# A change to a kernel

A Trainium2 kernel in raw Bass. Each change is traced through the code before it is run; then its result is given, and at the end why.

## The inputs

The reference program's inputs, by name, type and shape:

~~~text
x: float32 [4096, 128]
adj: int32 [4096, 4096]
L0_gnn_Wq: float32 [128, 128]
L0_gnn_Wk: float32 [128, 128]
L0_ffn_Wg: float32 [128, 8]
L0_ffn_bg: float32 [8]
L0_ffn_bias: float32 [8]
L0_ffn_W1: float32 [8, 128, 256]
L0_ffn_b1: float32 [8, 256]
L0_ffn_W2: float32 [8, 256, 128]
L0_ffn_b2: float32 [8, 128]
~~~

## The kernel

This version passes the check below. Parts that the changes do not touch are left out, as marked.

~~~python
from contextlib import ExitStack
import concourse.bass as bass
from concourse import mybir
F32 = mybir.dt.float32
F16 = mybir.dt.float16
BF16 = mybir.dt.bfloat16
I32 = mybir.dt.int32
ALU = mybir.AluOpType
ACT = mybir.ActivationFunctionType
AX_X = mybir.AxisListType.X
P = 128
SUB = 4
PAIR = 2
AHEAD = 4
# ... lines 15 to 17 left out
W_SCALE = 64.0
# ... lines 19 to 22 left out
def gnn_moe_layer(nc, x, adj, Wq, Wk, Wg, bg, bias, W1, b1, W2, b2, out):
    N, D = x.shape
    E_N, _, F = W1.shape
    T = N // P
    CH = SUB * P
    C = N // CH
    SW = PAIR * P
    S = N // SW
    QS = 4
    QW = QS * SW
    NQ = N // QW
    FB = F // P
    B = E_N * FB
# ... lines 36 to 41 stand in the diff
        def sb(name, shape, dt):
            return ctx.enter_context(nc.sbuf_tensor(name, shape, dt))
        def ps(name, shape, dt):
            return ctx.enter_context(nc.psum_tensor(name, shape, dt))
        def sem(name):
            return ctx.enter_context(nc.semaphore(name))
        base = sb("base", [P, T, D], F32)
        xn = sb("xn", [P, T, D], F32)
        xa = sb("xa", [P, T, D + 1], F16)
        xl = sb("xl", [P, T, D], BF16)
        kqh = sb("kqh", [P, 2, N], F16)
        kql = sb("kql", [P, 2, N], BF16)
        adj_in = sb("adj_in", [P, 2, SUB, QW], I32)
        noedge = sb("noedge", [P, RING, SUB, SW], BF16)
        e_f = sb("e_f", [P, 2, PAIR * CH], F32)
        e_h = sb("e_h", [P, 2, PAIR * CH], F16)
        e_l = sb("e_l", [P, 2, PAIR * CH], BF16)
        w1h = sb("w1h", [P, E_N * F], F16)
        w1l = sb("w1l", [P, E_N * F], BF16)
# ... lines 61 to 67 stand in the diff
        wg = sb("wg", [P, E_N], F32)
        wgh = sb("wgh", [P, E_N], F16)
        wgl = sb("wgl", [P, E_N], BF16)
# ... lines 71 to 79 stand in the diff
        ident_h = sb("ident_h", [P, P], F16)
        ident_b = sb("ident_b", [P, P], BF16)
        mask_i = sb("mask_i", [P, P], BF16)
# ... lines 83 to 85 left out
        mv = sb("mv", [P, T, 2], F32)
        veps = sb("veps", [P, T], F32)
        rstd = sb("rstd", [P, T], F32)
        xc = sb("xc", [P, 2, SUB, D], F32)
        xth = sb("xth", [P, 2, CH], F16)
        xtl = sb("xtl", [P, 2, CH], BF16)
        ss = sb("ss", [P, 2, SUB * 2], F32)
        rn = sb("rn", [P, 2, SUB * 2], F32)
        den = sb("den", [P, 2, SUB], F32)
# ... lines 95 to 101 left out
        kn, kch, kcl = e_f, e_h, e_l
        sq = noedge[:, AHEAD:].rearrange("p (u r) s j -> p u (r s j)", u=2).bitcast(F32)
        h_f = w1_in[:, 0:2 * CH].rearrange("p (u n) -> p u n", u=2)
        h_h = w1_in[:, 2 * CH:3 * CH].bitcast(F16).rearrange("p (u n) -> p u n", u=2)
        h_l = w1_in[:, 3 * CH:4 * CH].bitcast(BF16).rearrange("p (u n) -> p u n", u=2)
        x2h, x2l = kqh[:, 0, :], kql[:, 0, :]
        ps_s = ps("ps_s", [P, 2, PAIR * CH], F32)
        ps_o = ps("ps_o", [P, SUB, 2 * P], F32)
        ps_z = ps("ps_z", [P, CH], F32)
        ps_y = ps("ps_y", [P, SUB, D], F32)
        kq_rows = [ps_s[:, 0, :], ps_o[:].rearrange("p s d -> p (s d)")]
        y_of = [ps_y[:], ps_o[:, 0:2, :].rearrange("p s (h d) -> p (s h) d", d=D)]
        x_in = [sem(f"x_in{i}") for i in range(4)]
        w_in = sem("w_in")
        wff_in = sem("wff_in")
        adj_s = [sem("adj_in0"), sem("adj_in1")]
        b2_moved = sem("b2_moved")
        out_s = sem("out_s")
        k_set = sem("k_set")
        k_ok = sem("k_ok")
# ... lines 122 to 127 stand in the diff
        xc_ok = sem("xc_ok")
        xa_ok = sem("xa_ok")
        xn_ok = sem("xn_ok")
        xl_ok = sem("xl_ok")
        xt_ps = sem("xt_ps")
        xth_ok = sem("xth_ok")
        xtl_ok = sem("xtl_ok")
        kq_ps = sem("kq_ps")
        sq_ok = sem("sq_ok")
        ss_ok = sem("ss_ok")
        rn_ok = sem("rn_ok")
        kn_ok = sem("kn_ok")
        kch_ok = sem("kch_ok")
        kcl_ok = sem("kcl_ok")
        kt_ps = sem("kt_ps")
        kth_ok = sem("kth_ok")
        ktl_ok = sem("ktl_ok")
        conv = sem("conv")
        s_ps = sem("s_ps")
        e_ok = sem("e_ok")
        eh_ok = sem("eh_ok")
        el_ok = sem("el_ok")
        pv = sem("pv")
# ... lines 151 to 157 left out
        g_ps = sem("g_ps")
        g_rd = sem("g_rd")
        g_d = sem("g_d")
        g_e = sem("g_e")
        z_ps = sem("z_ps")
        h_ok = sem("h_ok")
        hh_ok = sem("hh_ok")
        hl_ok = sem("hl_ok")
        y_ps = sem("y_ps")
        done = sem("done")
# ... lines 168 to 173 stand in the diff
            for n in range(lo, 1):
                turn(n, n % 2)
            with eng.Fori(1, C - 4, 2) as n1:
                for k in range(2):
                    turn(n1 + k, 1 - k)
            for n in range(C - 3, C + 1):
                turn(n, n % 2)
# ... lines 181 to 187 left out
        def _(sp):
            for i in range(4):
                n = T // 4
                sp.dma_start(base[:, i * n:(i + 1) * n, :],
                             x.rearrange("(i t p) d -> i p t d", i=4, p=P)[i]).then_inc(x_in[i], 16)
# ... lines 193 to 199 stand in the diff
                load_adj(0, q)
            with sp.Fori(1, C) as c:
                for q in range(NQ):
                    sp.wait_ge(conv, c * S + QS * (q - 1))
                    load_adj(c, q)
            with sp.Fori(0, C) as c:
                sp.wait_ge(done, c + 1)
                sp.dma_start(out.rearrange("(c s p) d -> c p s d", s=SUB, p=P)[c],
                             base[:, bass.ds(c * SUB, SUB), :]).then_inc(out_s, 16)
            sp.wait_ge(out_s, 16 * C)
        @block.gpsimd
        def _(pool):
# ... lines 212 to 218 stand in the diff
                                        pattern=[[-1, P]], channel_multiplier=1).then_inc(k_ok, 1)
            nc.gpsimd.affine_select(out=least[:], in_=least[:], compare_op=ALU.is_ge, fill=0.0, base=0,
                                    pattern=[[-1, E_N], [1, E_N]], channel_multiplier=0).then_inc(k_ok, 1)
            for i in range(4):
                pool.wait_ge(st_ok, i + 1)
                r = slice(i * T // 4, (i + 1) * T // 4)
                nc.gpsimd.tensor_tensor(rstd[:, r], veps[:, r], half[:, r], ALU.pow).then_inc(rs_ok, 1)
            def turn(n, u):
                if exists(n + 2):
                    pool.wait_ge(xa_ok, n + 3)
                    t = bass.ds((n + 2) * SUB, SUB)
                    nc.gpsimd.tensor_tensor(xl[:, t, :], xc[:, u], xa[:, t, 0:D], ALU.subtract).then_inc(xl_ok, 1)
# ... lines 231 to 237 stand in the diff
        @block.scalar
        def _(act):
# ... lines 240 to 296 stand in the diff
            def gate(c):
                act.wait_ge(g_d, c + 1)
                A.activation(pe_[:], lg[:], ACT.Exp).then_inc(g_e, 1)
# ... lines 300 to 336 stand in the diff
            pe.wait_ge(k_ok, 5)
            pe.wait_ge(w_in, 7 * 16)
            for k in range(2):
# ... lines 340 to 374 stand in the diff
                pe.wait_ge(conv, n + 1)
                p = n & (S - 1)
                ch = bass.ds(((n >> (S.bit_length() - 1)) & (C - 1)) * CH, CH)
                for b in range(PAIR):
                    o = ps_s[:, u, b * CH:(b + 1) * CH]
                    j = bass.ds(p * SW + b * P, P)
                    for s in range(SUB):
                        M.matmul(o[:, s * P:(s + 1) * P],
# ... lines 383 to 386 left out
                    mm = M.matmul(o, kql[:, 1, j], kqh[:, 0, ch], start=False, stop=True, skip_group_check=True)
                mm.then_inc(s_ps, 1)
            def attend(n, p, u):
                pe.wait_ge(el_ok, n + 1)
                for b in range(PAIR):
                    j = p * PAIR + b
                    for s in range(SUB):
                        w = slice(b * CH + s * P, b * CH + (s + 1) * P)
                        M.matmul(ps_o[:, s, 0:D + 1], e_h[:, u, w], tile(xa, j), start=False, stop=False,
                                 skip_group_check=True)
                        M.matmul(ps_o[:, s, 0:D], e_h[:, u, w], tile(xl, j), start=False, stop=False,
                                 skip_group_check=True)
                        mm = M.matmul(ps_o[:, s, 0:D + 1], e_l[:, u, w], tile(xa, j), start=False, stop=True,
                                      skip_group_check=True)
                mm.then_inc(pv, 1)
            def hidden(m, c, p, dst):
                ch = bass.ds(c * CH, CH)
                f = bass.ds(p * P, P)
# ... lines 405 to 421 stand in the diff
                pe.wait_ge(l2_x, c + 1)
                for s in range(SUB):
                    mm = M.transpose(ps_z[:, s * P:(s + 1) * P], xc[:, 0, s, :], ident[:])
                mm.then_inc(t_ps, 1)
            def gate(c):
                pe.wait_ge(t_l, c + 1)
                for s in range(SUB):
                    o = ps_z[:, s * E_N:(s + 1) * E_N]
                    i = bass.ds(c * CH + s * P, P)
                    M.matmul(o, x2h[:, i], wgh[:], start=True, stop=False)
                    M.matmul(o, x2h[:, i], wgl[:], start=False, stop=False)
                    mm = M.matmul(o, x2l[:, i], wgh[:], start=False, stop=True)
                mm.then_inc(g_ps, 1)
            def clear():
# ... lines 436 to 441 stand in the diff
                if not ffn:
                    def turn(p0, first=False):
                        for k in range(QS):
                            n = c * S + p0 + k
                            pe.wait_ge(e_ok, n + 1)
                            scores(n + 2, k % 2)
                            if first and k == 0:
                                if c > 0:
                                    pe.wait_ge(o_free, c)
                                clear()
                            attend(n, p0 + k, k % 2)
                    turn(0, first=True)
                    for lo, hi, prepare in ((QS, MID, transposes), (MID, LATE, gate), (LATE, S, None)):
                        with pe.Fori(lo, hi - QS + 1, QS) as p0:
                            turn(p0)
# ... lines 457 to 459 left out
                for p in range(S):
                    u, n, m = p % 2, c * S + p, (c - LAG) * B + p
                    if p == MID:
                        pe.wait_ge(t_l, c)
                    elif p == LATE:
                        pe.wait_ge(g_rd, c)
                    hidden(m, c - LAG, p, ps_z[:])
                    if not (last and p >= S - 2):
                        pe.wait_ge(e_ok, n + 1)
                        scores(n + 2, u)
                    if p == 0:
                        pe.wait_ge(o_free, c)
                        clear()
                    elif p == MID - 1:
                        pe.wait_ge(h_ok, m + 1)
                        transposes(c - 1)
# ... lines 476 to 518 stand in the diff
            q_rows = T // 4
            def stats(i):
                dve.wait_ge(x_in[i], 16)
                for t in range(i * q_rows, (i + 1) * q_rows):
                    V.bn_stats(st[:, t, :], base[:, t, :])
                dve.drain()
                for t in range(i * q_rows, (i + 1) * q_rows):
                    V.bn_aggr(mv[:, t, :], st[:, t, :])
                dve.drain()
                r = slice(i * q_rows, (i + 1) * q_rows)
                V.tensor_scalar(veps[:, r], mv[:, r, 1], LN_EPS, None, ALU.add).then_inc(st_ok, 1)
            def turn(n, u):
                if exists(n):
                    dve.wait_ge(rn_ok, n + 1)
                    V.scalar_tensor_tensor(kn[:, u].rearrange("p (a d) -> p a d", d=D),
# ... lines 534 to 579 stand in the diff
                V.tensor_scalar(noedge[:, bass.ds(n & (RING - 1), 1)].rearrange("p a s j -> p (a s) j"),
                                adj_in[:, b, :, q * SW:(q + 1) * SW], 0, None, ALU.is_le).then_inc(conv, 1)
            def low(n, u):
                dve.wait_ge(eh_ok, n + 1)
                V.tensor_tensor(e_l[:, u], e_f[:, u], e_h[:, u], ALU.subtract).then_inc(el_ok, 1)
            def hidden(m, u):
                dve.wait_ge(hh_ok, m + 1)
                V.tensor_tensor(h_l[:, u], h_f[:, u], h_h[:, u], ALU.subtract).then_inc(hl_ok, 1)
            def gather(m, c, e, y=ps_y):
                dve.wait_ge(y_ps, m + 1)
                for s in range(SUB):
                    V.scalar_tensor_tensor(tile(base, c * SUB + s), y[:, s, :],
                                           cw[:, bass.ds(c & 1, 1), s, bass.ds(e, 1)].rearrange("p a e -> p (a e)"),
                                           tile(base, c * SUB + s), ALU.mult, ALU.add)
                dve.drain()
# ... lines 595 to 614 stand in the diff
                                           ALU.mult, ALU.add)
                dve.drain()
            def second_stats(c):
                for s in range(SUB):
                    V.bn_stats(st[:, s, :], tile(base, c * SUB + s))
                dve.drain()
                for s in range(SUB):
                    V.bn_aggr(mv[:, s, :], st[:, s, :])
                dve.drain()
                V.tensor_scalar(veps[:, 0:SUB], mv[:, 0:SUB, 1], LN_EPS, None, ALU.add).then_inc(l2_st, 1)
            def normalise(c):
                dve.wait_ge(l2_rs, c + 1)
                for s in range(SUB):
                    V.tensor_scalar(xc[:, 0, s, :], tile(base, c * SUB + s), mv[:, s, 0:1], rstd[:, s:s + 1],
                                    ALU.subtract, ALU.mult)
                dve.drain().then_inc(l2_x, 1)
            def transposed(c):
                dve.wait_ge(t_h, c + 1)
                ch = bass.ds(c * CH, CH)
                V.tensor_tensor(x2l[:, ch], ps_z[:], x2h[:, ch], ALU.subtract).then_inc(t_l, 1)
            def read_gate(c):
                dve.wait_ge(g_ps, c + 1)
                V.scalar_tensor_tensor(lg[:], ps_z[:, 0:SUB * E_N].rearrange("p (s e) -> p s e", e=E_N),
                                       1.0 / W_SCALE, gb[:, 0:1, :].broadcast_to([P, SUB, E_N]),
                                       ALU.mult, ALU.add).then_inc(g_rd, 1)
                dve.drain()
            def rank_gate(c):
                V.tensor_tensor(lg[:], lg[:], gb[:, 1:2, :].broadcast_to([P, SUB, E_N]), ALU.add)
                dve.drain()
                for s in range(SUB):
                    V.tensor_tensor(diff[:, s], lg[:, s:s + 1, :].broadcast_to([P, E_N, E_N]),
                                    lg[:, s, :].unsqueeze(2).broadcast_to([P, E_N, E_N]), ALU.subtract)
                V.tensor_reduce(top[:, 0], lg[:], AX_X, ALU.max)
                dve.drain()
                for s in range(SUB):
                    V.tensor_tensor(diff[:, s], diff[:, s], least[:], ALU.is_ge)
                V.tensor_tensor(lg[:], lg[:], top[:, 0].unsqueeze(2).broadcast_to([P, SUB, E_N]),
                                ALU.subtract).then_inc(g_d, 1)
                dve.drain()
                V.tensor_reduce(rank[:], diff[:], AX_X, ALU.add)
                dve.drain()
            def weigh(c):
                dve.wait_ge(g_e, c + 1)
                V.scalar_tensor_tensor(rank[:], rank[:], 2.0, pe_[:], ALU.is_lt, ALU.mult)
                dve.drain()
                V.tensor_reduce(top[:, 0], rank[:], AX_X, ALU.add)
                dve.drain()
                V.reciprocal(top[:, 1], top[:, 0])
                dve.drain()
# ... lines 664 to 666 left out
                dve.drain()
# ... lines 668 to 672 left out
            def b2_part(i):
                if i == 0:
                    V.tensor_scalar(b2_in[:, 0, :], b2_in[:, 0, :], W_SCALE, None, ALU.mult)
                    dve.drain()
                V.tensor_copy(b2_s[:, i, :], b2_in[:, i, :]).then_inc(b2_ok, 1)
                if i < 2:
# ... lines 679 to 684 stand in the diff
                    u, n, m = p % 2, c * S + p, (c - LAG) * B + p
                    q, k = p // QS + 1, p % QS
                    if ffn:
                        hidden(m, u)
                    if prep and p == MID - 1:
                        transposed(c - 1)
                    if prep and p == LATE - 1:
# ... lines 692 to 696 left out
                    if not (last and p == S - 1):
                        if prep or p > 0:
                            dve.wait_ge(pv, n)
                        low(n + 1, 1 - u)
                    if p == S - 1:
                        finish(c)
                    if ffn and u == 1:
# ... lines 704 to 754 stand in the diff
def kernel(**inputs):
    import numpy as _np
# ... lines 757 to 772 left out
~~~

## The check

Each version is built for the chip and then run in the instruction-level simulator with its race detector on. The run must end, and the outputs must be finite and agree with the reference within bounds. A version can fail by a data race, a semaphore race, a deadlock, NaN or inf, wrong values, a read of memory that it has not written, or a refusal by the build. The simulator fills memory that was never written with NaN and refuses most reads of bytes that still belong to an earlier tile. The race detector takes semaphore waits and drains, with what follows from them, as order. Queue order serves between TensorE's matmuls and transposes, except in the row-tile case below; on another engine it does not order a compute instruction's write after an earlier compute instruction's read, whatever the distance. It also counts as data races, when nothing orders them, two engines on one PSUM bank and 32-partition quadrant, reads included; two matmuls from different row tiles of one tiling mode into one bank and quadrant; and two Pool instructions in which different Q7 cores both read or both write the same 16 partitions, the cores being counted from each operand's start partition. A wait on an engine's compute instruction covers its earlier compute instructions. Most reads of SBUF or PSUM bytes last written under another tensor's name are refused, padding included.

## Change 1, to the kernel above

~~~diff
--- before.py
+++ after.py
@@ -36,6 +36,7 @@
     LAG = 2
     MID, LATE = S // 2, 3 * S // 4
     PREP = 4
+    PIECES = 8
     SC = 1.0 / (UNIT_SCALE * UNIT_SCALE)
     assert B == S and D == P and FB == PAIR
     with ExitStack() as ctx:
@@ -61,7 +62,7 @@
         w2h = sb("w2h", [P, B * D], F16)
         w2l = sb("w2l", [P, B * D], BF16)
         w1_in = sb("w1_in", [P, E_N * F], F32)
-        w2_in = adj_in[:, 1, 0:2, :].bitcast(F32).rearrange("p s n -> p (s n)")
+        w2_in = sb("w2_in", [P, B * D], F32)
         wkq_in = sb("wkq_in", [P, 2, D], F32)
         wkqh = sb("wkqh", [P, 2 * D], F16)
         wkql = sb("wkql", [P, 2 * D], BF16)
@@ -71,9 +72,9 @@
         gb = sb("gb", [P, 2, E_N], F32)
         b1_in = sb("b1_in", [B, P], F32)
         b1c = sb("b1c", [P, B], F32)
-        b2_in = sb("b2_in", [1, 3, E_N * D], F32)
-        b2_s = sb("b2_s", [1, 3, E_N * D], BF16)
-        b2_p = sb("b2_p", [3, E_N * D], BF16)
+        b2_in = sb("b2_in", [E_N, 3, D], F32)
+        b2_s = sb("b2_s", [E_N, 3, D], BF16)
+        b2_p = sb("b2_p", [3, E_N, D], BF16)
         ones3 = sb("ones3", [3, P], BF16)
         zero1 = sb("zero1", [1, 2 * D], F16)
         ident = sb("ident", [P, P], F32)
@@ -122,6 +123,7 @@
         wt_ps = sem("wt_ps")
         w_h = sem("w_h")
         w_l = sem("w_l")
+        wff_h = sem("wff_h")
         b2_ok = sem("b2_ok")
         st_ok = sem("st_ok")
         rs_ok = sem("rs_ok")
@@ -168,6 +170,10 @@
         block = ctx.enter_context(nc.Block())
         def tile(m, t):
             return m[:, bass.ds(t, 1), :].rearrange("p a d -> p (a d)")
+        def piece(i, parts):
+            k, n = divmod(i, PIECES // 2)
+            w = E_N * F // (PIECES // 2)
+            return parts[k], (w1_in, w2_in)[k], slice(n * w, (n + 1) * w)
         def exists(n):
             return not isinstance(n, int) or 0 <= n < C
         def turns(eng, lo, turn):
@@ -193,7 +199,7 @@
             rows = adj.rearrange("(c s p) (q w) -> c q p s w", s=SUB, p=P, w=QW)
             def load_adj(c, q):
                 sp.dma_start(adj_in[:, q % 2], rows[c, q]).then_inc(adj_s[q % 2], 16)
-            sp.wait_ge(w_l, 3)
+            sp.wait_ge(wff_in, 32)
             for q in range(NQ):
                 if q >= 2:
                     sp.wait_ge(conv, QS * (q - 1))
@@ -212,7 +218,7 @@
             for m, v in ((ident, 0.0), (ident_h, 0.0), (ident_b, 0.0), (mask_i, 0.0), (half, -0.5),
                          (least, LEAST), (ones3, 1.0), (zero1, 0.0)):
                 nc.gpsimd.memset(m[:], v).then_inc(k_set, 1)
-            nc.gpsimd.memset(xa[:, :, D:D + 1], 1.0).then_inc(k_set, 1)
+            nc.gpsimd.memset(xa[:, :, D:D + 1], 2.0).then_inc(k_set, 1)
             pool.wait_ge(k_set, 9)
             for m, v in ((ident, 1.0), (ident_h, 1.0), (ident_b, 1.0), (mask_i, MASK)):
                 nc.gpsimd.affine_select(out=m[:], in_=m[:], compare_op=ALU.not_equal, fill=v, base=0,
@@ -231,7 +237,10 @@
                 if exists(n + 1):
                     pool.wait_ge(ss_ok, n + 2)
                     nc.gpsimd.tensor_tensor(rn[:, 1 - u], ss[:, 1 - u], half[:, 0:2 * SUB], ALU.pow).then_inc(rn_ok, 1)
-            turns(pool, -2, turn)
+                if exists(n):
+                    pool.wait_ge(kch_ok, n + 1)
+                    nc.gpsimd.tensor_tensor(kcl[:, u], kn[:, u], kch[:, u], ALU.subtract).then_inc(kcl_ok, 1)
+            turns(pool, -3, turn)
             with pool.Fori(0, C) as c:
                 pool.wait_ge(l2_st, c + 1)
                 nc.gpsimd.tensor_tensor(rstd[:, 0:SUB], veps[:, 0:SUB], half[:, 0:SUB], ALU.pow).then_inc(l2_rs, 1)
@@ -240,57 +249,56 @@
             A = nc.scalar
             for dst, src in ((wkq_in[:, 0, :], Wk), (wkq_in[:, 1, :], Wq),
                              (b1_in[:], b1.rearrange("e (b f) -> (e b) f", f=P)), (wg[:], Wg),
-                             (b2_in[:, 0, :], b2.rearrange("(a e) d -> a (e d)", a=1)),
+                             (b2_in[:, 0, :], b2),
                              (gb[:, 0, :], bg.rearrange("(a e) -> a e", a=1).broadcast_to([P, E_N])),
                              (gb[:, 1, :], bias.rearrange("(a e) -> a e", a=1).broadcast_to([P, E_N]))):
                 act.dma_start(dst, src).then_inc(w_in, 16)
             act.dma_start(w1_in[:].rearrange("p (e f) -> p e f", e=E_N),
                           W1.rearrange("e d f -> d e f")).then_inc(wff_in, 16)
-            act.dma_start(w2_in.rearrange("p (g d) -> p g d", d=D),
+            act.dma_start(w2_in[:].rearrange("p (g d) -> p g d", d=D),
                           W2.rearrange("e (b f) d -> f (e b) d", f=P)).then_inc(wff_in, 16)
             act.wait_ge(wt_ps, 1)
             A.activation(wkqh[:], ps_y[:, 0:2, :].rearrange("p a d -> p (a d)"), ACT.Copy, scale=W_SCALE).then_inc(w_h, 1)
             A.activation(b1c[:], ps_y[:, 2, 0:B], ACT.Copy)
             A.activation(wgh[:], wg[:], ACT.Copy, scale=W_SCALE).then_inc(w_h, 1)
             def turn(n, u):
+                if exists(n):
+                    act.wait_ge(kn_ok, n + 1)
+                    if exists(n - 2):
+                        act.wait_ge(kt_ps, n - 1)
+                    A.activation(kch[:, u], kn[:, u], ACT.Copy).then_inc(kch_ok, 1)
                 if exists(n - 1):
                     act.wait_ge(kt_ps, n)
                     A.activation(kqh[:, :, bass.ds((n - 1) * CH, CH)],
                                  ps_s[:, 1, 0:CH].bitcast(F16).rearrange("p (k i) -> p k i", k=2),
                                  ACT.Copy).then_inc(kth_ok, 1)
-                if exists(n):
-                    act.wait_ge(kn_ok, n + 1)
-                    A.activation(kch[:, u], kn[:, u], ACT.Copy).then_inc(kch_ok, 1)
-                if exists(n + 1):
-                    act.wait_ge(kq_ps, n + 2)
-                    A.activation(sq[:, 1 - u], kq_rows[1 - u], ACT.Square).then_inc(sq_ok, 1)
                 if exists(n + 2):
-                    t = bass.ds((n + 2) * SUB, SUB)
-                    act.wait_ge(xc_ok, n + 3)
-                    A.activation(xa[:, t, 0:D], xc[:, u], ACT.Copy).then_inc(xa_ok, 1)
-                    act.wait_ge(xt_ps, n + 3)
-                    A.activation(xth[:, u], ps_z[:], ACT.Copy).then_inc(xth_ok, 1)
-                    A.activation(xn[:, t, :], xc[:, u], ACT.Copy).then_inc(xn_ok, 1)
-            turn(-2, 0)
-            turn(-1, 1)
-            act.wait_ge(wff_in, 32)
-            A.activation(w2h[:], w2_in, ACT.Copy, scale=W_SCALE).then_inc(w_h, 1)
-            A.activation(w1h[:], w1_in[:], ACT.Copy, scale=W_SCALE).then_inc(w_h, 1)
-            turns(act, 0, turn)
-            def exps(n, u):
+                    act.wait_ge(kq_ps, n + 3)
+                    A.activation(sq[:, u], kq_rows[u], ACT.Square).then_inc(sq_ok, 1)
+                if exists(n + 3):
+                    t = bass.ds((n + 3) * SUB, SUB)
+                    act.wait_ge(xc_ok, n + 4)
+                    A.activation(xa[:, t, 0:D], xc[:, 1 - u], ACT.Copy).then_inc(xa_ok, 1)
+                    act.wait_ge(xt_ps, n + 4)
+                    A.activation(xth[:, 1 - u], ps_z[:], ACT.Copy).then_inc(xth_ok, 1)
+                    A.activation(xn[:, t, :], xc[:, 1 - u], ACT.Copy).then_inc(xn_ok, 1)
+            turns(act, -3, turn)
+            def exps(n, u, between=None):
                 act.wait_ge(s_ps, n + 1)
                 A.activation(e_f[:, u], ps_s[:, u], ACT.Exp, scale=SC).then_inc(e_ok, 1)
+                if between:
+                    between()
                 act.wait_ge(e_ok, n + 1)
                 A.activation(e_h[:, u], e_f[:, u], ACT.Copy).then_inc(eh_ok, 1)
-            def hidden(m, p, u, src, others=False):
+            def hidden(m, p, u):
                 act.wait_ge(z_ps, m + 1)
-                if others:
-                    act.wait_ge(hl_ok, m - 1)
-                A.activation(h_f[:, u], src, ACT.Relu, scale=1.0 / W_SCALE, bias=b1c[:, bass.ds(p, 1)]).then_inc(h_ok, 1)
+                A.activation(h_f[:, u], ps_z[:], ACT.Relu, scale=1.0 / W_SCALE, bias=b1c[:, bass.ds(p, 1)]).then_inc(h_ok, 1)
                 act.wait_ge(h_ok, m + 1)
-                if others:
-                    act.wait_ge(y_ps, m - 1)
                 A.activation(h_h[:, u], h_f[:, u], ACT.Copy).then_inc(hh_ok, 1)
+            def weights_high(i):
+                dst, src, r = piece(i, (w1h, w2h))
+                act.wait_ge(wff_in, 32)
+                A.activation(dst[:, r], src[:, r], ACT.Copy, scale=W_SCALE).then_inc(wff_h, 1)
             def transposed(c):
                 act.wait_ge(t_ps, c + 1)
                 A.activation(x2h[:, bass.ds(c * CH, CH)], ps_z[:], ACT.Copy).then_inc(t_h, 1)
@@ -300,37 +308,46 @@
             exps(0, 0)
             def chunk(c, ffn, last):
                 prep = not isinstance(c, int) or c > 0
+                c_is_first = not prep
                 for p in range(S):
                     u, n = p % 2, c * S + p
                     if ffn:
-                        hidden((c - LAG) * B + p, p, u, ps_z[:])
+                        hidden((c - LAG) * B + p, p, u)
                     if not (last and p == S - 1):
                         if prep or p > 0:
                             act.wait_ge(el_ok, n)
                             act.wait_ge(pv, n)
-                        exps(n + 1, 1 - u)
-                    if prep and p == MID - 1:
-                        transposed(c - 1)
-                    if prep and p == LATE:
+                        exps(n + 1, 1 - u, (lambda: transposed(c - 1)) if prep and p == MID - 1 else None)
+                    if c_is_first and 2 <= p < 2 + PIECES:
+                        weights_high(p - 2)
+                    if prep and p == LATE + 1:
                         gate(c - 1)
-                    if not ffn and c == 0 and p == LATE:
+                    if c_is_first and p == S - 1:
                         act.wait_ge(b2_ok, 3)
                         for i in range(3):
-                            act.dma_start(b2_p[i:i + 1, :], b2_s[:, i, :]).then_inc(b2_moved, 16)
+                            act.dma_start(b2_p[i:i + 1], b2_s[:, i:i + 1, :]).then_inc(b2_moved, 16)
             chunk_loops(act, chunk)
-            def experts(c, lo, hi):
-                with act.Fori(lo, hi - 1, 2) as e0:
-                    for v in range(2):
-                        for u in range(FB):
-                            p = (e0 + v) * FB + u
-                            hidden(c * B + p, p, u, ps_s[:, v, u * CH:(u + 1) * CH], others=True)
-            experts(C - 2, 0, PREP + 2)
-            transposed(C - 1)
-            experts(C - 2, PREP + 2, PREP + 4)
-            gate(C - 1)
-            if PREP + 4 < E_N:
-                experts(C - 2, PREP + 4, E_N)
-            experts(C - 1, 0, E_N)
+            for g in range(LAG * E_N):
+                c, e, v = C - LAG + g // E_N, g % E_N, g % 2
+                if g < 2:
+                    act.wait_ge(el_ok, C * S - 1 + g)
+                    act.wait_ge(pv, C * S - 1 + g)
+                for u in range(FB):
+                    p = e * FB + u
+                    m, w = c * B + p, slice(u * CH, (u + 1) * CH)
+                    act.wait_ge(z_ps, m + 1)
+                    if g >= 2:
+                        act.wait_ge(hl_ok, m - 3)
+                    A.activation(e_f[:, v, w], ps_s[:, v, w], ACT.Relu, scale=1.0 / W_SCALE,
+                                 bias=b1c[:, p:p + 1]).then_inc(h_ok, 1)
+                    act.wait_ge(h_ok, m + 1)
+                    if g >= 2:
+                        act.wait_ge(y_ps, m - 3)
+                    A.activation(e_h[:, v, w], e_f[:, v, w], ACT.Copy).then_inc(hh_ok, 1)
+                if g == PREP + 1:
+                    transposed(C - 1)
+                elif g == PREP + 3:
+                    gate(C - 1)
         @block.tensor
         def _(pe):
             M = nc.tensor
@@ -340,35 +357,37 @@
                 M.transpose(ps_y[:, k, :], wkq_in[:, k, :], ident[:])
             M.transpose(ps_y[:, 2, 0:B], b1_in[:], ident[0:B, 0:B]).then_inc(wt_ps, 1)
             def turn(n, u):
-                if exists(n + 1):
-                    pe.wait_ge(xth_ok, n + 2)
-                    pe.wait_ge(xtl_ok, n + 2)
-                    for s in range(SUB):
-                        o = kq_rows[1 - u][:, s * 2 * D:(s + 1) * 2 * D]
-                        t = slice(s * P, (s + 1) * P)
-                        M.matmul(o, xth[:, 1 - u, t], wkqh[:], start=True, stop=False)
-                        M.matmul(o, xth[:, 1 - u, t], wkql[:], start=False, stop=False)
-                        mm = M.matmul(o, xtl[:, 1 - u, t], wkqh[:], start=False, stop=True)
-                    mm.then_inc(kq_ps, 1)
-                if exists(n + 2):
-                    pe.wait_ge(xc_ok, n + 3)
-                    for s in range(SUB):
-                        mm = M.transpose(ps_z[:, s * P:(s + 1) * P], xc[:, u, s, :], ident[:])
-                    mm.then_inc(xt_ps, 1)
-                if exists(n):
-                    pe.wait_ge(kch_ok, n + 1)
-                    pe.wait_ge(kcl_ok, n + 1)
+                if exists(n - 1):
+                    pe.wait_ge(kcl_ok, n)
+                    if exists(n - 2):
+                        pe.wait_ge(kth_ok, n - 1)
+                        pe.wait_ge(ktl_ok, n - 1)
                     for s in range(SUB):
                         for k in range(2):
                             i = slice((2 * s + k) * D, (2 * s + k + 1) * D)
                             w = slice((k * SUB + s) * P, (k * SUB + s + 1) * P)
-                            M.transpose(ps_s[:, 1, 0:CH].bitcast(F16)[:, w], kch[:, u, i], ident_h[:])
-                            mm = M.transpose(ps_s[:, 1, CH:2 * CH].bitcast(BF16)[:, w], kcl[:, u, i], ident_b[:])
+                            M.transpose(ps_s[:, 1, 0:CH].bitcast(F16)[:, w], kch[:, 1 - u, i], ident_h[:])
+                            mm = M.transpose(ps_s[:, 1, CH:2 * CH].bitcast(BF16)[:, w], kcl[:, 1 - u, i], ident_b[:])
                     mm.then_inc(kt_ps, 1)
-            turn(-2, 0)
+                if exists(n + 2):
+                    pe.wait_ge(xth_ok, n + 3)
+                    pe.wait_ge(xtl_ok, n + 3)
+                    for s in range(SUB):
+                        o = kq_rows[u][:, s * 2 * D:(s + 1) * 2 * D]
+                        t = slice(s * P, (s + 1) * P)
+                        M.matmul(o, xth[:, u, t], wkqh[:], start=True, stop=False)
+                        M.matmul(o, xth[:, u, t], wkql[:], start=False, stop=False)
+                        mm = M.matmul(o, xtl[:, u, t], wkqh[:], start=False, stop=True)
+                    mm.then_inc(kq_ps, 1)
+                if exists(n + 3):
+                    pe.wait_ge(xc_ok, n + 4)
+                    for s in range(SUB):
+                        mm = M.transpose(ps_z[:, s * P:(s + 1) * P], xc[:, 1 - u, s, :], ident[:])
+                    mm.then_inc(xt_ps, 1)
+            turn(-3, 1)
             pe.wait_ge(w_h, 1)
             pe.wait_ge(w_l, 1)
-            turns(pe, -1, turn)
+            turns(pe, -2, turn)
             pe.wait_ge(kth_ok, C)
             pe.wait_ge(ktl_ok, C)
             def scores(n, u):
@@ -405,17 +424,18 @@
                 M.matmul(dst, w1h[:, f], x2h[:, ch], start=True, stop=False)
                 M.matmul(dst, w1h[:, f], x2l[:, ch], start=False, stop=False)
                 M.matmul(dst, w1l[:, f], x2h[:, ch], start=False, stop=True).then_inc(z_ps, 1)
-            def project(m, e, u, y=ps_y):
+            def project(m, e, u, y=ps_y, parts=(h_h, h_l)):
                 pe.wait_ge(hl_ok, m + 1)
                 if u == 0:
-                    M.matmul(y[:], ones3[:], b2_p[:, bass.ds(e * D, D)].unsqueeze(1).broadcast_to([3, SUB, D]),
+                    M.matmul(y[:], ones3[:], b2_p[:, bass.ds(e, 1), :].broadcast_to([3, SUB, D]),
                              start=True, stop=False, skip_group_check=True)
                 d = bass.ds((e * FB + u) * D, D)
+                hi, lo = parts
                 for s in range(SUB):
                     w = slice(s * P, (s + 1) * P)
-                    M.matmul(y[:, s, :], h_h[:, u, w], w2h[:, d], start=False, stop=False, skip_group_check=True)
-                    M.matmul(y[:, s, :], h_h[:, u, w], w2l[:, d], start=False, stop=False, skip_group_check=True)
-                    mm = M.matmul(y[:, s, :], h_l[:, u, w], w2h[:, d], start=False, stop=(u == FB - 1),
+                    M.matmul(y[:, s, :], hi[:, u, w], w2h[:, d], start=False, stop=False, skip_group_check=True)
+                    M.matmul(y[:, s, :], hi[:, u, w], w2l[:, d], start=False, stop=False, skip_group_check=True)
+                    mm = M.matmul(y[:, s, :], lo[:, u, w], w2h[:, d], start=False, stop=(u == FB - 1),
                                   skip_group_check=True)
                 mm.then_inc(y_ps, 1)
             def transposes(c):
@@ -436,6 +456,11 @@
                 for s in range(0, SUB, 2):
                     M.matmul(ps_o[:, s:s + 2, :], zero1[:, 0:P], zero1[:].unsqueeze(1).broadcast_to([1, 2, 2 * D]),
                              start=True, stop=True, skip_group_check=True)
+            def left_blocks(g):
+                c, e = C - LAG + g // E_N, g % E_N
+                for u in range(FB):
+                    p = e * FB + u
+                    hidden(c * B + p, c, p, ps_s[:, g % 2, u * CH:(u + 1) * CH])
             scores(0, 0)
             scores(1, 1)
             def chunk(c, ffn, last):
@@ -476,43 +501,30 @@
                     elif p == LATE - 1:
                         pe.wait_ge(h_ok, m + 1)
                         gate(c - 1)
+                    elif last and p >= S - 2:
+                        pe.wait_ge(e_ok, n + 1)
+                        left_blocks(p - (S - 2))
                     attend(n, p, u)
                     project(m, p // FB, u)
             chunk(0, False, False)
             chunk(1, False, False)
             pe.wait_ge(b2_moved, 48)
-            pe.wait_ge(w_h, 4)
+            pe.wait_ge(wff_h, PIECES)
+            pe.wait_ge(w_l, 1 + PIECES)
             with pe.Fori(LAG, C - 1) as c:
                 chunk(c, True, False)
             chunk(C - 1, True, True)
-            def blocks(c, e, v):
+            for g in range(LAG * E_N):
+                c, e, v = C - LAG + g // E_N, g % E_N, g % 2
+                parts = [m[:, v, :].rearrange("p (u n) -> p u n", u=2) for m in (e_h, e_l)]
                 for u in range(FB):
-                    p = e * FB + u
-                    hidden(c * B + p, c, p, ps_s[:, v, u * CH:(u + 1) * CH])
-            def outputs(c, e, v):
-                for u in range(FB):
-                    project(c * B + e * FB + u, e, u, y_of[v])
-            def experts(c, lo, hi):
-                with pe.Fori(lo, hi - 1, 2) as e0:
-                    for v in range(2):
-                        blocks(c, e0 + v + 1, 1 - v)
-                        outputs(c, e0 + v, v)
-            def last_experts(c):
-                blocks(c, E_N - 1, 1)
-                outputs(c, E_N - 2, 0)
-                if c + 1 < C:
-                    blocks(c + 1, 0, 0)
-                outputs(c, E_N - 1, 1)
-            blocks(C - 2, 0, 0)
-            experts(C - 2, 0, PREP)
-            transposes(C - 1)
-            experts(C - 2, PREP, PREP + 2)
-            gate(C - 1)
-            if PREP + 2 < E_N - 2:
-                experts(C - 2, PREP + 2, E_N - 2)
-            last_experts(C - 2)
-            experts(C - 1, 0, E_N - 2)
-            last_experts(C - 1)
+                    project(c * B + e * FB + u, e, u, y_of[v], parts)
+                if g == PREP:
+                    transposes(C - 1)
+                elif g == PREP + 2:
+                    gate(C - 1)
+                if g + 2 < LAG * E_N:
+                    left_blocks(g + 2)
         @block.vector
         def _(dve):
             V = nc.vector
@@ -534,46 +546,41 @@
                                            kq_rows[u].rearrange("p (a d) -> p a d", d=D), UNIT_SCALE,
                                            rn[:, u].unsqueeze(2).broadcast_to([P, 2 * SUB, D]),
                                            ALU.mult, ALU.mult).then_inc(kn_ok, 1)
-                if exists(n - 1):
-                    dve.wait_ge(kt_ps, n)
-                    V.tensor_copy(kql[:, :, bass.ds((n - 1) * CH, CH)],
-                                  ps_s[:, 1, CH:2 * CH].bitcast(BF16).rearrange("p (k i) -> p k i", k=2)).then_inc(ktl_ok, 1)
                 if exists(n + 2):
-                    if exists(n):
-                        dve.wait_ge(xn_ok, n + 1)
-                        dve.wait_ge(xl_ok, n + 1)
-                    for s in range(SUB):
-                        t = (n + 2) * SUB + s
-                        V.tensor_scalar(xc[:, u, s, :], tile(base, t), mv[:, bass.ds(t, 1), 0], rstd[:, bass.ds(t, 1)],
-                                        ALU.subtract, ALU.mult)
-                    dve.drain().then_inc(xc_ok, 1)
-                if isinstance(n, int) and n == -2:
-                    stats(2)
-                if exists(n):
-                    dve.wait_ge(kch_ok, n + 1)
-                    V.tensor_tensor(kcl[:, u], kn[:, u], kch[:, u], ALU.subtract).then_inc(kcl_ok, 1)
+                    dve.wait_ge(xth_ok, n + 3)
+                    V.tensor_tensor(xtl[:, u], ps_z[:], xth[:, u], ALU.subtract).then_inc(xtl_ok, 1)
                 if exists(n + 1):
                     dve.wait_ge(sq_ok, n + 2)
                     V.tensor_reduce(ss[:, 1 - u], sq[:, 1 - u].rearrange("p (a d) -> p a d", d=D), AX_X, ALU.add)
                     dve.drain()
                     V.tensor_scalar(ss[:, 1 - u], ss[:, 1 - u], (W_SCALE * COS_EPS) ** 2, None,
                                     ALU.max).then_inc(ss_ok, 1)
-                if exists(n + 2):
-                    dve.wait_ge(xth_ok, n + 3)
-                    V.tensor_tensor(xtl[:, u], ps_z[:], xth[:, u], ALU.subtract).then_inc(xtl_ok, 1)
+                if exists(n + 3):
+                    if exists(n + 1):
+                        dve.wait_ge(xn_ok, n + 2)
+                        dve.wait_ge(xl_ok, n + 2)
+                    for s in range(SUB):
+                        t = (n + 3) * SUB + s
+                        V.tensor_scalar(xc[:, 1 - u, s, :], tile(base, t), mv[:, bass.ds(t, 1), 0],
+                                        rstd[:, bass.ds(t, 1)], ALU.subtract, ALU.mult)
+                    dve.drain().then_inc(xc_ok, 1)
+                if exists(n - 1):
+                    dve.wait_ge(kt_ps, n)
+                    V.tensor_copy(kql[:, :, bass.ds((n - 1) * CH, CH)],
+                                  ps_s[:, 1, CH:2 * CH].bitcast(BF16).rearrange("p (k i) -> p k i", k=2)).then_inc(ktl_ok, 1)
             stats(0)
             stats(1)
             dve.wait_ge(rs_ok, 1)
-            turn(-2, 0)
+            turn(-3, 1)
             dve.wait_ge(w_h, 2)
             V.scalar_tensor_tensor(wkql[:], ps_y[:, 0:2, :].rearrange("p a d -> p (a d)"), W_SCALE, wkqh[:],
                                    ALU.mult, ALU.subtract).then_inc(w_l, 1)
             V.scalar_tensor_tensor(wgl[:], wg[:], W_SCALE, wgh[:], ALU.mult, ALU.subtract)
+            turn(-2, 0)
+            stats(2)
+            dve.wait_ge(rs_ok, 3)
+            turn(-1, 1)
             stats(3)
-            turn(-1, 1)
-            dve.wait_ge(w_h, 4)
-            V.scalar_tensor_tensor(w2l[:], w2_in, W_SCALE, w2h[:], ALU.mult, ALU.subtract).then_inc(w_l, 1)
-            V.scalar_tensor_tensor(w1l[:], w1_in[:], W_SCALE, w1h[:], ALU.mult, ALU.subtract).then_inc(w_l, 1)
             dve.wait_ge(rs_ok, 4)
             turns(dve, 0, turn)
             def convert(n, b, q):
@@ -595,20 +602,18 @@
             def finish(c):
                 dve.wait_ge(pv, (c + 1) * S)
                 V.tensor_scalar(den[:, 0], ps_o[:, :, D], TINY, None, ALU.max)
+                dve.drain()
+                V.reciprocal(den[:, 1], den[:, 0])
                 V.tensor_scalar(self_w[:], ps_o[:, :, D], 0.0, 0.5, ALU.is_le, ALU.mult)
-                dve.drain()
-                V.reciprocal(den[:, 1], den[:, 0])
-                V.tensor_scalar(self_w[:], self_w[:], 0.5, None, ALU.add)
-                dve.drain()
-                V.tensor_scalar(den[:, 1], den[:, 1], 0.5, None, ALU.mult)
                 dve.drain()
                 for s in range(SUB):
                     t = c * SUB + s
                     last = V.scalar_tensor_tensor(tile(base, t), ps_o[:, s, 0:D], den[:, 1, s:s + 1], tile(base, t),
                                                   ALU.mult, ALU.add)
                 last.then_inc(o_free, 1)
-                dve.drain()
             def residual(c):
+                V.tensor_scalar(self_w[:], self_w[:], 0.5, None, ALU.add)
+                dve.drain()
                 for s in range(SUB):
                     t = c * SUB + s
                     V.scalar_tensor_tensor(tile(base, t), tile(xn, t), self_w[:, s:s + 1], tile(base, t),
@@ -679,6 +684,10 @@
                     dve.wait_ge(b2_ok, i + 1)
                     V.tensor_tensor(b2_in[:, i + 1, :], b2_in[:, i, :], b2_s[:, i, :], ALU.subtract)
                     dve.drain()
+            def weights_low(i):
+                (dst, hi), src, r = piece(i, ((w1l, w1h), (w2l, w2h)))
+                dve.wait_ge(wff_h, i + 1)
+                V.scalar_tensor_tensor(dst[:, r], src[:, r], W_SCALE, hi[:, r], ALU.mult, ALU.subtract).then_inc(w_l, 1)
             def chunk(c, ffn, last):
                 prep = not isinstance(c, int) or c > 0
                 for p in range(S):
@@ -704,51 +713,42 @@
                         gather(m, c - LAG, p // FB)
                     if prep and p in prepare:
                         prepare[p](c - 1)
-                    if not ffn and c == 0 and p >= LATE - 3 and p < LATE:
-                        b2_part(p - (LATE - 3))
+                    if not prep and 3 <= p < 3 + PIECES:
+                        weights_low(p - 3)
+                    if not prep and LATE <= p < LATE + 3:
+                        b2_part(p - LATE)
                 if ffn:
                     dve.drain().then_inc(done, 1)
             prepare = {0: residual, 2: second_stats, 4: normalise, LATE: rank_gate, LATE + 2: weigh}
             chunk_loops(dve, chunk)
-            def low_parts(c, e):
+            def left_low(g):
+                v = g % 2
                 for u in range(FB):
-                    hidden(c * B + e * FB + u, u)
-            def last_of(c, e):
-                return c * B + e * FB + FB - 1
-            def experts(c, lo, hi):
-                with dve.Fori(lo, hi - 1, 2) as e0:
-                    for v in range(2):
-                        low_parts(c, e0 + v + 1)
-                        gather(last_of(c, e0 + v), c, e0 + v, y_of[v])
-            low_parts(C - 2, 0)
-            residual(C - 1)
-            second_stats(C - 1)
-            experts(C - 2, 0, PREP - 2)
-            normalise(C - 1)
-            experts(C - 2, PREP - 2, PREP)
-            low_parts(C - 2, PREP + 1)
-            transposed(C - 1)
-            gather(last_of(C - 2, PREP), C - 2, PREP, y_of[0])
-            low_parts(C - 2, PREP + 2)
-            gather(last_of(C - 2, PREP + 1), C - 2, PREP + 1, y_of[1])
-            read_gate(C - 1)
-            rank_gate(C - 1)
-            if PREP + 2 < E_N - 2:
-                experts(C - 2, PREP + 2, E_N - 2)
-            for e in range(E_N - 2, E_N):
-                if e + 1 < E_N:
-                    low_parts(C - 2, e + 1)
-                else:
-                    low_parts(C - 1, 0)
-                gather(last_of(C - 2, e), C - 2, e, y_of[e % 2])
-                if e == E_N - 2:
+                    w = slice(u * CH, (u + 1) * CH)
+                    dve.wait_ge(hh_ok, (C - LAG) * B + g * FB + u + 1)
+                    V.tensor_tensor(e_l[:, v, w], e_f[:, v, w], e_h[:, v, w], ALU.subtract).then_inc(hl_ok, 1)
+            def left_gather(g):
+                gather((C - LAG) * B + g * FB + FB - 1, C - LAG + g // E_N, g % E_N, y_of[g % 2])
+            left_low(0)
+            for g in range(LAG * E_N):
+                if g + 1 < LAG * E_N:
+                    left_low(g + 1)
+                if g == PREP:
+                    transposed(C - 1)
+                left_gather(g)
+                if g == 0:
+                    residual(C - 1)
+                elif g == 1:
+                    second_stats(C - 1)
+                elif g == 2:
+                    normalise(C - 1)
+                elif g == PREP + 2:
+                    read_gate(C - 1)
+                    rank_gate(C - 1)
+                elif g == PREP + 3:
                     weigh(C - 1)
-            dve.drain().then_inc(done, 1)
-            experts(C - 1, 0, E_N - 2)
-            low_parts(C - 1, E_N - 1)
-            gather(last_of(C - 1, E_N - 2), C - 1, E_N - 2, y_of[0])
-            gather(last_of(C - 1, E_N - 1), C - 1, E_N - 1, y_of[1])
-            dve.drain().then_inc(done, 1)
+                if g % E_N == E_N - 1:
+                    dve.drain().then_inc(done, 1)
 _INS = ["x", "adj", "L0_gnn_Wq", "L0_gnn_Wk", "L0_ffn_Wg", "L0_ffn_bg", "L0_ffn_bias",
         "L0_ffn_W1", "L0_ffn_b1", "L0_ffn_W2", "L0_ffn_b2"]
 _OUTS = [((4096, 128), "float32")]
~~~

### Trace

1. The diff in order.
- `PIECES = 8`; `w2_in` becomes its own tensor instead of a view of `adj_in`; `b2_in` and `b2_s` are reshaped to put experts on partitions, and `b2_p` to [3, E_N, D]; semaphore `wff_h` and helper `piece` are added.
- SP waits `wff_in` 32 instead of `w_l` 3. Pool sets the extra `xa` column to 2.0, takes over `kcl`, and starts at turn -3.
- ACT: `turn` is reordered, `exps` gains `between`, `weights_high` moves into chunk 0, the tail uses `e_f`/`e_h` in place of `h_f`/`h_h`.
- PE: `turn` is reordered; `left_blocks` writes `ps_s` from p 14 and 15 of the last chunk and in the tail; `project` takes `parts`.
- DVE: `turn`, `finish`, `residual` and `weights_low` change, and the tail becomes `left_low`/`left_gather`.

2. Sizes: N=4096, T=32, C=8, S=B=16, E_N=8, FB=2, MID=8, LATE=12. `w2_in` adds 8 KiB per partition. `b2_in` falls from 12 to 1.5 KiB and `b2_s` from 6 to 0.75 KiB, so the total shrinks.

3. Do the weight pieces cover everything? `piece(i)` gives width 512 and four slices each of `w1_in` and `w2_in`, 2048 columns each. ACT makes pieces at p 2..9 of chunk 0 after `wff_in` 32; DVE makes low parts at p 3..10 after `wff_h`. PE waits `wff_h` 8 and `w_l` 1+8 before chunk 2. `h_f` overwrites `w1_in` only after a `z_ps` that follows those waits. This closes. SP's changed wait protects no bytes, since `adj_in` has no second user now.

4. `b2`: the DMA goes from `b2_s[:, i:i+1, :]`, [8,1,128], to `b2_p[i:i+1]`, [1,8,128]. Element counts agree at 1024, and each side starts its partitions in dim 0. Whether the builder wants equal shapes is not printed; that is a small residue. `b2_part` runs at p 12..14 and ACT waits `b2_ok` 3 at p 15, so that order closes.

5. The doubled column: `den` is now twice the sum, and its reciprocal equals the earlier half reciprocal. `self_w` is written before the second drain of `finish`; `residual` adds 0.5 and drains before use, which also covers the `base` writes. Values agree.

6. Does the reordered preparation leave an unguarded slot? Take turn n.
- PE `kq(n+2)` overwrites `kq_rows[u]`, last read by `kn(n)` and `sq(n)`. The wait `xtl_ok` n+3 comes from DVE turn n after `kn(n)`; `xth_ok` n+3 comes from ACT turn n-1, after `sq(n)` in turn n-2.
- `ps_z` for n+3 follows the same `xth_ok`/`xtl_ok` pair. At n=-3 nothing was there before.
- `xc[:, 1-u]` waits `xn_ok` n+2 and `xl_ok` n+2, and `xn` follows `xt_ps` on ACT.
- `kch`/`kcl` slot u: ACT waits `kt_ps` n-1, covering PE's reads of n-2, and Pool's write follows `kch_ok` n+1.
- `kn[:, u]`: `rn_ok` n+1 follows Pool's `kcl(n-2)`.
- In the Fori at n=1, `exists(n - 2)` is true and waits for 0, which is harmless.
Inside a turn the chains are DVE `kn` to ACT `kch` to Pool `kcl`, DVE `xtl` to PE `kq` to ACT `sq`, and DVE `xc` to PE `xt` to ACT `xth`. No cycle appears. `stats(2)` and `rs_ok` 3 precede chunk 2, the first that needs rows 16 and up.

7. Could `between` deadlock at p=7? In an ffn chunk PE issues the transposes after `h_ok` m+1, before `attend(n)`, and ACT has already given `h_ok` m+1. In chunk 1 they follow the p=7 attend, which needs only `el_ok` n+1 from the previous turn of `exps`/`low`. `gate` at p=13 waits `g_d`, given at DVE p=12. Neither stalls.

8. The last chunk, c=7, ffn with `last` True: `m = (c - LAG) * B + p`, so m=80..95. `hidden` on PE ends with `.then_inc(z_ps, 1)`, whatever the block. Does the count still name the block that ACT waits for once `left_blocks` is interleaved? By hand:
- p=14: `hidden(94, ..., ps_z)` brings `z_ps` to 95. `scores` is skipped. `elif last and p >= S - 2` waits `e_ok` 127 and calls `left_blocks(0)`: blocks 96 and 97 into `ps_s[:, 0]`, bringing `z_ps` to 96 and 97. Then `attend` and `project(94)`, which waits `hl_ok` 95.
- p=15: `hidden(95, ..., ps_z)` brings `z_ps` to 98; `left_blocks(1)` brings it to 100.
ACT at p=15 runs `hidden(95, 15, 1)`: `act.wait_ge(z_ps, m + 1)`, that is 96, then the Relu from `ps_z`. The value 96 is reached by the first block of `left_blocks(0)`, one PE turn before `hidden(95)` is issued.

9. Does another wait hold ACT back? At p=14 ACT waits `z_ps` 95, `el_ok` 126, `pv` 126, then `s_ps` 128 for `exps(127)`; `scores(127)` was issued at p=13. At p=15 the final `exps` is skipped. `pv` 126 is the attend of n=125, before the p=14 turn. None follows PE's `hidden(95)`. In the other direction, PE's `hidden(95)` stands behind `hl_ok` 95, which descends from ACT's `hidden(94)`, not from its read for 95. So ACT's read of `ps_z` and PE's write of `ps_z` for block 95 have no order. Both touch one bank over all four quadrants; the Trainium skill's PSUM page says the chip does not arbitrate such an overlap between TensorE and ScalarE. An early ACT would also use block 94's sums. All increments come from PE in order, so this is a misnumbered count rather than competing increments.

10. The rest of the tail: ACT waits `el_ok` and `pv` 127 and 128 before reusing `e_f`/`e_h` slots, and `hl_ok` m-3, `y_ps` m-3 from g=2. By then total counts match m again. For g=0, `z_ps` 97 is already passed and the block it names was written earlier, so that read is ordered.

11. Weighing: steps 2 to 7 close apart from the small shape question in step 4. Step 9 leaves a missing order that exists on every schedule, with wrong sums only a possible consequence. The forecast is a data race on `ps_z` at p=15 of the last chunk.

Verdict before the run: it fails with a data race (chance of passing: 6 in 100).

### Result

The version deadlocked.

~~~text
DeadlockException: Deadlock detected!
simulate(): machine quiescent with 32 timeline(s) still parked — deadlock:
  core 0 I-1261: parked on SemWait { wait: SyncWait { sync_type: semaphore, id: 119, ant_name: Some("xc_ok"), wait_mode: sem_ge_imm, wait_value: Some(3), wait_reg: None }, receive_overhead_ns: 29 }
  core 0 I-158: parked on SemWait { wait: SyncWait { sync_type: semaphore, id: 117, ant_name: Some("st_ok"), wait_mode: sem_ge_imm, wait_value: Some(4), wait_reg: None }, receive_overhead_ns: 35 }
[cut]
~~~

## Trying a fix

The cut message shows two waits: `st_ok` 4, made only by Pool's `rstd` loop, and `xc_ok` 3, asked by ACT and PE in turn -1. Pool's loop precedes its turns, so `xl_ok` 1 needs `stats(3)` first. DVE's `turn(-1, 1)`, before it writes `xc` for chunk 2, waits `xl_ok` 1, and the diff moved `stats(3)` behind that turn. DVE and Pool then wait on each other. The repair must give the fourth `st_ok` before that wait; swapping the two DVE lines does so and keeps Pool's loop. Step 9 of the trace found a second, independent fault: `z_ps` 96 comes from `left_blocks(0)`, while block 95 brings 98. ACT's last `hidden` must wait FB counts more, which keeps the early blocks.

~~~diff
--- before.py
+++ after.py
@@ -291,6 +291,6 @@
                 act.wait_ge(e_ok, n + 1)
                 A.activation(e_h[:, u], e_f[:, u], ACT.Copy).then_inc(eh_ok, 1)
-            def hidden(m, p, u):
-                act.wait_ge(z_ps, m + 1)
+            def hidden(m, p, u, ahead=0):
+                act.wait_ge(z_ps, m + 1 + ahead)
                 A.activation(h_f[:, u], ps_z[:], ACT.Relu, scale=1.0 / W_SCALE, bias=b1c[:, bass.ds(p, 1)]).then_inc(h_ok, 1)
                 act.wait_ge(h_ok, m + 1)
@@ -313,5 +313,5 @@
                     u, n = p % 2, c * S + p
                     if ffn:
-                        hidden((c - LAG) * B + p, p, u)
+                        hidden((c - LAG) * B + p, p, u, FB if last and p == S - 1 else 0)
                     if not (last and p == S - 1):
                         if prep or p > 0:
@@ -580,6 +580,6 @@
             stats(2)
             dve.wait_ge(rs_ok, 3)
+            stats(3)
             turn(-1, 1)
-            stats(3)
             dve.wait_ge(rs_ok, 4)
             turns(dve, 0, turn)
~~~

`stats(3)` needs only its input DMA, so Pool passes its loop before DVE asks for `xl_ok` 1. At p=15 of the last chunk ACT waits `z_ps` 98, which PE's block 95 gives without needing ACT's read of it, so no new cycle arises; block 96 again waits 97. No memory is added. The left-out lines and races that the deadlock hid remain the risk, though the printed slots recount cleanly. Chance of passing: 84 in 100.

The patched version passed the check.

The run confirms that both mends together pass; `ahead` was not tested alone, nor was the patched version run on a chip. The start-up cycle is cured, giving up the placing of `turn(-1, 1)` ahead of `stats(3)`. Pool need not have passed its loop when DVE asks for `xl_ok` 1, as the try says; it only no longer needs a DVE instruction behind that wait. Neither "must" holds. For "must give the fourth `st_ok`", Pool could take its fourth `rstd` piece after early turns. For "must wait FB counts more", PE could issue `left_blocks(0)` after `hidden(95)`.

## Why change 1 failed

An engine's stream stops at its wait, so a set-up loop holds back whatever that engine signals later; the rule comes from the code. Before the change `stats(3)` stood before `turn(-1, 1)`, and that turn normalised chunk 1 with no `xl_ok` wait. A chip would hang too: the Trainium skill's page on debugging hangs lists unsatisfiable semaphore waits as a cause (not run on a chip).

The trace in hindsight. Step 6 went wrong. It ended "No cycle appears" after following chains inside one turn only, and it counted `xl_ok` n+2 as a guard on `xc` without asking what Pool has to finish before its first turn. Pool's printed loop, set beside the new order of the DVE prologue, shows the cycle before any run.

The same step says chunk 2 is the first that needs rows 16 and up. A quarter is 8 tiles, or two chunks, so tile 16 begins chunk 4 and chunk 2 needs only `rs_ok` 2.

Steps 8 and 9 recount correctly: `z_ps` reaches 96 at the first left block, while ACT waits for 96 to read block 95 from `ps_z`. The first run stopped long before that point, and the patched version mends both faults at once, so no run showed the race by itself. It rests on the printed code. Step 11 forecast it as the result because the earlier cycle was missed; its claim that steps 2 to 7 close is false for step 6.

To carry over. When a software pipeline's start or its set-up is moved, run every engine's prologue by hand, and for each wait that is new or whose surroundings moved check that its producer is not held, directly or through other engines, by an earlier wait that needs a later instruction of the waiting engine.
